# A change to a kernel

A Trainium2 kernel in raw Bass. Each change is traced through the code before it is run; then its result is given, and at the end why.

## The kernel

This version passes the check below.

~~~python
from contextlib import ExitStack
import numpy as np
import concourse.bass as bass
from concourse import mybir
F32 = mybir.dt.float32
F16 = mybir.dt.float16
I32 = mybir.dt.int32
ALU = mybir.AluOpType
ACT = mybir.ActivationFunctionType
AX_X = mybir.AxisListType.X
P = 128
BLOCK = 16
GRID_MAX = 6.0
SCALE_FLOOR = 1e-12
LN_EPS = 1e-5
EXPONENT = 0x7F800000
ROUND = 1.5 * 2.0 ** 22
TIES_DOWN = 1.0 - 2.0 ** -22
H_SHRINK = 2.0 ** -5
class Line:
    def __init__(self, sem):
        self.sem, self.count, self.queue = sem, 0, []
    def step(self, run, after=(), mark=True):
        self.count += mark
        self.queue.append((run, [m for m in after if m is not None], mark))
        return (self.sem, self.count) if mark else None
    def load(self, out, in_, sem, total, after=()):
        total[0] += 16
        self.queue.append((lambda e: e.dma_start(out, in_).then_inc(sem, 16), [m for m in after if m is not None], False))
        return (sem, total[0])
    def emit(self, engine):
        reached = {}
        for run, after, mark in self.queue:
            for sem, value in after:
                if reached.get(id(sem), 0) < value:
                    engine.wait_ge(sem, value)
                    reached[id(sem)] = value
            instruction = run(engine)
            if mark:
                instruction.then_inc(self.sem, 1)
def build(nc, x, ctx_kv, g_xattn, g_ffn, Wk, Wv, bv, Wq, bq, Wo, bo, w_gate, w_up, w_down, out):
    NBATCH, SEQ, D = x.shape
    KEYS = ctx_kv.shape[1]
    HID = w_gate.shape[0]
    KD, KH = D // P, HID // P
    TILES = SEQ // P
    NT = NBATCH * TILES
    ROWS = NBATCH * KEYS
    CT = -(-ROWS // P)
    HALF = ROWS // 2
    BANK = 512
    CHUNKS = [(c, min(BANK, HID - c)) for c in range(0, HID, BANK)]
    XBLK, HBLK = D // BLOCK, HID // BLOCK
    SLOTS = 4
    SOFT = float(D) ** -0.5
    assert D == BANK and HID % P == 0 and HALF <= BANK and 2 * HALF == ROWS
    ctx = ExitStack()
    with ctx:
        def sb(name, shape, dt=F32):
            return ctx.enter_context(nc.sbuf_tensor(name, shape, dt))
        def sem(name):
            return ctx.enter_context(nc.semaphore(name))
        wgu_hi = sb("wgu_hi", [P, KD, 2 * HID], F16)
        wgu_lo = sb("wgu_lo", [P, KD, 2 * HID], F16)
        wd = sb("wd", [P, 2 * KH * D], F16)
        wd_hi = wd[:, 0:KH * D].rearrange("p (k n) -> p k n", k=KH)
        wd_lo = wd[:, KH * D:2 * KH * D].rearrange("p (k n) -> p k n", k=KH)
        keyq = sb("keyq", [P, KD, ROWS])
        keyb = sb("keyb", [P, ROWS])
        valo = sb("valo", [P, NBATCH, D])
        ident = sb("ident", [P, P])
        neg_half = sb("neg_half", [P, TILES])
        scal = sb("scal", [P, 16])
        tanh_a, tanh_f = scal[:, 0:1], scal[:, 1:2]
        p_gu, inv_gu, h_fold, h_floor = (scal[:, i:i + 1] for i in (2, 3, 4, 5))
        p_d, inv_d, out_fold = (scal[:, i:i + 1] for i in (6, 7, 8))
        top_gu, top_d, all_gu, all_d = (scal[:, i:i + 1] for i in (9, 10, 11, 12))
        minus_round, plus_round = sb("minus_round", [P, 1]), sb("plus_round", [P, 1])
        neg_inv_gu = scal[:, 13:14]
        bias_rows = sb("bias_rows", [2 * KD, P])
        bias_cols = sb("bias_cols", [P, 2 * KD])
        bq_col, bv_col = bias_cols[:, 0:KD], bias_cols[:, KD:2 * KD]
        bqk_col = sb("bqk_col", [P, KD])
        ring = sb("ring", [P, SLOTS * TILES * D])
        SLOT = TILES * D
        def x_tile(t):
            s = (t // TILES) % SLOTS * SLOT + t % TILES * D
            return ring[:, s:s + D]
        def stage(i):
            return ring[:, i * SLOT:(i + 1) * SLOT].rearrange("p (r n) -> p r n", r=KD)
        stage_a, stage_b, w_T = stage(1), stage(2), stage(3)
        valo_raw = ring[:, 2 * SLOT:2 * SLOT + CT * D].rearrange("p (r n) -> p r n", r=CT)
        wd32 = wd[:, :].bitcast(F32)
        ctx_nat = wd32[:, 0:CT * D].rearrange("p (r n) -> p r n", r=CT)
        ctx_T = wd32[:, CT * D:CT * D + KD * ROWS].rearrange("p (k n) -> p k n", k=KD)
        vo = wd32[:, 0:KD * D].rearrange("p (k n) -> p k n", k=KD)
        arena = sb("arena", [P, 2 * KH * D])
        taken = [0]
        def cut(n):
            taken[0] += n
            assert taken[0] <= 2 * KH * D
            return arena[:, taken[0] - n:taken[0]]
        h_buf = [None, cut(HID)]
        h_q = cut(HID)
        hT = [[cut(HID // 2).bitcast(F16).rearrange("p (k n) -> p k n", k=KH) for _ in range(2)] for _ in range(2)]
        down_raw = arena[:, 0:taken[0]].rearrange("p (r n) -> p r n", r=KD)
        silu = [cut(BANK) for _ in range(2)]
        h_buf[0] = cut(HID)
        h_v, h_c = cut(HID), cut(HID)
        assert CT * D <= 2 * SLOT - HID
        h_early = {1: ring[:, 4 * SLOT - HID:4 * SLOT], 2: ring[:, 2 * SLOT:2 * SLOT + HID]}
        def h_of(t):
            return h_early[t] if t in h_early else h_buf[t % 2]
        xn1 = sb("xn1", [P, TILES, D])
        xnT = [sb(f"xnT{i}", [P, KD, P]) for i in range(2)]
        prob = sb("prob", [P, TILES, KEYS])
        probT = sb("probT", [KEYS, TILES * P])
        xwork = sb("xwork", [P, 3 * D])
        x_v, x_c, x_q = (xwork[:, i * D:(i + 1) * D] for i in range(3))
        xT = [[sb(f"xT{i}{part}", [P, KD, P], F16) for part in ("hi", "lo")] for i in range(2)]
        stats1 = sb("stats1", [P, TILES, 6])
        mv1 = sb("mv1", [P, TILES, 2])
        rstd1 = sb("rstd1", [P, TILES])
        stats2 = sb("stats2", [P, 6])
        mv2 = sb("mv2", [P, 2])
        rstd2 = sb("rstd2", [P, 1])
        neg_top = sb("neg_top", [P, TILES])
        den = sb("den", [P, TILES])
        rden = sb("rden", [P, TILES])
        x_s, x_r = sb("x_s", [P, XBLK]), sb("x_r", [P, XBLK])
        h_s, h_r = sb("h_s", [P, HBLK]), sb("h_r", [P, HBLK])
        NWB = 2 * KH * XBLK
        gu_s, gu_r = xwork[:, 0:NWB], xwork[:, NWB:2 * NWB]
        NDB = KD * HBLK
        d_s, d_r = sb("d_s", [P, NDB]), sb("d_r", [P, NDB])
        bo_rows = sb("bo_rows", [P, D])[:, :]
        bank = [ctx.enter_context(nc.psum_tensor(f"bank{i}", [P, BANK], F32)) for i in range(8)]
        gate_ps, up_ps = bank[0:2], bank[2:4]
        down_ps, att_ps = bank[4], bank[5]
        turn_ps = bank[6:8]
        pe, act, dve, pool, sp = (Line(sem(f"done_{n}")) for n in ("pe", "act", "dve", "pool", "sp"))
        loads = [0]
        def load(out_, in_, name, after=()):
            return sp.load(out_, in_, sem(name), [0], after)
        bank_free = {}
        def blocks(ap):
            return ap.rearrange("p (b k) -> p b k", k=BLOCK)
        def spread(ap):
            n = ap.shape[1]
            return ap.rearrange("p (b k) -> p b k", k=1).broadcast_to([P, n, BLOCK])
        turns, turn_banks = [0], (6, 7)
        weight_turns, weight_banks = [0], (2, 3, 4)
        def turn(sources, ready, count=turns, banks=turn_banks):
            b = banks[count[0] % len(banks)]
            count[0] += 1
            at = bank[b]
            n = sum(s.shape[0] for s in sources)
            col = 0
            for i, s in enumerate(sources):
                rows = s.shape[0]
                def run(e, s=s, rows=rows, col=col):
                    return e.transpose(at[0:s.shape[1], col:col + rows], s, ident[0:rows, 0:rows])
                done = pe.step(run, after=[ident_ready] + list(ready) + bank_free.get(b, []), mark=(i == len(sources) - 1))
                col += rows
            return b, at[:, 0:n], done
        def high_part(src, done, hi, free=(), factor=None):
            if factor is None:
                return act.step(lambda e: e.copy(hi, src), after=[done] + list(free))
            return act.step(lambda e: e.activation(hi, src, ACT.Copy, scale=factor), after=[done] + list(free))
        def low_part(b, src, high, hi, lo, free=(), factor=None):
            if factor is None:
                n = dve.step(lambda e: e.tensor_tensor(lo, src, hi, ALU.subtract), after=[high] + list(free))
            else:
                n = dve.step(lambda e: e.scalar_tensor_tensor(lo, src, factor, hi, ALU.mult, ALU.subtract), after=[high] + list(free))
            bank_free[b] = [high, n]
            return high, n
        def split(b, src, done, hi, lo, free=(), factor=None):
            return low_part(b, src, high_part(src, done, hi, free, factor), hi, lo, free, factor)
        def block_tops(src, s, after):
            return dve.step(lambda e: e.tensor_reduce(s, blocks(src), axis=AX_X, op=ALU.max, apply_absolute_value=True), after=after)
        def block_scales(s, r, floor, after):
            a = dve.step(lambda e: e.tensor_scalar(s, s, 1.0 / GRID_MAX, floor, ALU.mult, ALU.max), after=after)
            b = dve.step(lambda e: e.reciprocal(r, s), after=[a])
            return dve.step(lambda e: e.tensor_scalar(r, r, TIES_DOWN, None, ALU.mult), after=[b])
        def times_blocks(line, dst, src, s, after):
            return line.step(lambda e: e.tensor_tensor(blocks(dst), blocks(src), spread(s), ALU.mult), after=after)
        def rounding(v, c, after):
            a = dve.step(lambda e: e.tensor_scalar(c.bitcast(I32), v.bitcast(I32), EXPONENT, None, ALU.bitwise_and), after=after)
            return dve.step(lambda e: e.tensor_scalar(c, c, 1.0, ROUND, ALU.max, ALU.mult), after=[a])
        def exponents(v, c, after):
            a = dve.step(lambda e: e.tensor_scalar(c.bitcast(I32), v.bitcast(I32), EXPONENT, None, ALU.bitwise_and), after=after)
            return act.step(lambda e: e.activation(c, c, ACT.Relu, scale=ROUND, bias=minus_round[:, :]), after=[a, minus_ready])
        def round_negated(v, c, after):
            a = dve.step(lambda e: e.scalar_tensor_tensor(v, c, ROUND, v, ALU.add, ALU.add), after=after)
            return dve.step(lambda e: e.scalar_tensor_tensor(v, c, ROUND, v, ALU.add, ALU.subtract), after=[a])
        def round_to_grid(v, c, after, line=dve):
            a = line.step(lambda e: e.tensor_tensor(v, v, c, ALU.add), after=after)
            return line.step(lambda e: e.tensor_tensor(v, v, c, ALU.subtract), after=[a])
        a = pool.step(lambda e: e.memset(ident[:, :], 0.0))
        ident_ready = pool.step(lambda e: e.affine_select(
            out=ident[:, :], in_=ident[:, :], compare_op=ALU.not_equal, fill=1.0, base=0,
            pattern=[[-1, P]], channel_multiplier=1), after=[a])
        half_ready = pool.step(lambda e: e.memset(neg_half[:, :], -0.5))
        minus_ready = pool.step(lambda e: e.memset(minus_round[:, :], -ROUND))
        plus_ready = pool.step(lambda e: e.memset(plus_round[:, :], ROUND))
        ctx_rows = ctx_kv.rearrange("b s d -> (b s) d")
        whole = ROWS // P
        by_rows = lambda w: w.rearrange("(r p) d -> p r d", p=P)
        kq_loaded = [[load(at[:, r, :], w[r * P:(r + 1) * P, :], f"ld_{name}{r}") for at, w, name in ((stage_a, Wk, "wk"), (stage_b, Wq, "wq"))]
                     for r in range(KD)]
        small = [load(bias_rows[0:KD, :], bq.rearrange("(r p) -> r p", p=P), "ld_bq"),
                 load(bias_rows[KD:2 * KD, :], bv.rearrange("(r p) -> r p", p=P), "ld_bv")]
        xs_loaded = [None] * NBATCH
        x_sems = [sem(f"ld_x{i}") for i in range(SLOTS)]
        x_totals = [[0] for _ in range(SLOTS)]
        x_rows = x.rearrange("b (r p) d -> b p r d", p=P)
        out_rows = out.rearrange("b (r p) d -> b p r d", p=P)
        st_sems = [sem(f"st_x{i}") for i in range(SLOTS)]
        st_totals = [[0] for _ in range(SLOTS)]
        def load_x(b, after=()):
            s = b % SLOTS
            dst = ring[:, s * SLOT:(s + 1) * SLOT].rearrange("p (r d) -> p r d", r=TILES)
            xs_loaded[b] = sp.load(dst, x_rows[b], x_sems[s], x_totals[s], after)
        pairs = []
        for j in range(KH // 2):
            pairs += [[(0, 2 * j), (0, 2 * j + 1)], [(1, 2 * j), (1, 2 * j + 1)]]
        if KH % 2:
            pairs.append([(0, KH - 1), (1, KH - 1)])
        gu_src = (w_gate, w_up)
        gu_loaded = []
        for j, ((m0, r0), (m1, r1)) in enumerate(pairs):
            if j == 1:
                ctx_loaded = [
                    load(ctx_nat[:, 0:whole, :], ctx_rows[0:whole * P, :].rearrange("(r p) d -> p r d", p=P), "ld_ctx"),
                    load(ctx_nat[0:ROWS - whole * P, whole, :], ctx_rows[whole * P:ROWS, :], "ld_ctx_tail"),
                ]
            if j == 4:
                load_x(0)
                small += [load(bo_rows, bo.rearrange("(a d) -> a d", a=1).broadcast_to([P, D]), "ld_bo"),
                          load(tanh_a, g_xattn.rearrange("(a d) -> a d", a=1).broadcast_to([P, 1]), "ld_ga"),
                          load(tanh_f, g_ffn.rearrange("(a d) -> a d", a=1).broadcast_to([P, 1]), "ld_gf")]
            base = 2 * j * D
            if m0 == m1:
                gu_loaded.append([load(arena[:, base:base + 2 * D].rearrange("p (r d) -> p r d", r=2),
                                       by_rows(gu_src[m0])[:, r0:r0 + 2, :], f"ld_gu{j}")])
            else:
                gu_loaded.append([load(arena[:, base + i * D:base + (i + 1) * D],
                                       gu_src[m][r * P:(r + 1) * P, :], f"ld_gu{j}_{i}")
                                  for i, (m, r) in enumerate(pairs[j])])
        def copy_out(src, dst, after, b, scale=None, bias=None):
            if scale is None and bias is None:
                m = act.step(lambda e: e.copy(dst, src), after=after)
            elif bias is None:
                m = act.step(lambda e: e.mul(dst, src, scale), after=after)
            else:
                m = act.step(lambda e: e.activation(dst, src, ACT.Identity, bias=bias), after=after)
            bank_free[b] = [m]
            return m
        mm_banks = [0]
        def product(shape, pairs_, after, b=None):
            if b is None:
                b = mm_banks[0] % 2
                mm_banks[0] += 1
            at = bank[b][0:shape[0], 0:shape[1]]
            for i, (l, r) in enumerate(pairs_):
                done = pe.step(lambda e, l=l, r=r, i=i: e.matmul(at, l, r, start=(i == 0), stop=(i == len(pairs_) - 1)),
                               after=list(after) + bank_free.get(b, []), mark=(i == len(pairs_) - 1))
            return b, at, done
        def transposed(nat, ready, free):
            out_ = []
            for r in range(KD):
                b, at, done = turn([nat[:, r, k * P:(k + 1) * P] for k in range(KD)], ready)
                out_.append(copy_out(at.rearrange("p (k n) -> p k n", k=KD), w_T[:, :, r * P:(r + 1) * P], [done] + list(free), b))
            return out_
        QK_BANKS = (0, 1, 5, 4)
        def attention_setup():
            nonlocal key_ready
            qk, done = [], None
            for r in range(KD):
                for m in range(KD):
                    done = pe.step(lambda e, r=r, m=m: e.matmul(bank[QK_BANKS[m]][:, 0:D], stage_a[:, r, m * P:(m + 1) * P], stage_b[:, r, :], start=(r == 0), stop=(r == KD - 1)),
                                   after=kq_loaded[r], mark=(r == KD - 1))
                    if r == KD - 1:
                        qk.append(copy_out(bank[QK_BANKS[m]][:, 0:D], w_T[:, m, :], [done], QK_BANKS[m]))
                yield
            b, at, bias_turned = turn([bias_rows[:, :]], small[0:2])
            bias_ready = copy_out(at, bias_cols[:, :], [bias_turned], b)
            wo_loaded = load(stage_b, by_rows(Wo), "ld_wo", after=[done])
            b = mm_banks[0] % 2
            mm_banks[0] += 1
            for m in range(KD):
                for r in range(KD):
                    done = pe.step(lambda e, b=b, m=m, r=r: e.matmul(bank[b][:, m:m + 1], stage_a[:, r, m * P:(m + 1) * P], bq_col[:, r:r + 1], start=(r == 0), stop=(r == KD - 1)),
                                   after=[bias_ready] + bank_free.get(b, []), mark=(r == KD - 1))
            bqk = copy_out(bank[b][:, 0:KD], bqk_col[:, :], [done], b)
            wv_loaded = load(stage_a, by_rows(Wv), "ld_wv", after=[done])
            ctx_done = []
            for r in range(CT):
                rows = min(P, ROWS - r * P)
                b, at, done = turn([ctx_nat[0:rows, r, k * P:(k + 1) * P] for k in range(KD)], ctx_loaded)
                ctx_done.append(copy_out(at.rearrange("p (k n) -> p k n", k=KD), ctx_T[:, :, r * P:r * P + rows], [done], b))
            ctx_nat_read = done
            yield
            key = []
            for m in range(KD):
                for j in range(2):
                    b, at, done = product([P, HALF], [(w_T[:, k, m * P:(m + 1) * P], ctx_T[:, k, j * HALF:(j + 1) * HALF]) for k in range(KD)], qk + ctx_done)
                    key.append(copy_out(at, keyq[:, m, j * HALF:(j + 1) * HALF], [done], b, scale=SOFT))
                yield
            key_mm = done
            for j in range(2):
                b, at, done = product([P, HALF], [(bqk_col[:, k:k + 1].broadcast_to([P, P]), ctx_T[:, k, j * HALF:(j + 1) * HALF]) for k in range(KD)], [bqk])
                key.append(copy_out(at, keyb[:, j * HALF:(j + 1) * HALF], [done], b, scale=SOFT))
            key_ready = key
            yield
            wo_T = transposed(stage_b, [wo_loaded], [key_mm])
            wo_read = wo_T[-1]
            yield
            vo_done = []
            for m in range(KD):
                b, at, done = product([P, D], [(stage_a[:, r, m * P:(m + 1) * P], w_T[:, r, :]) for r in range(KD)], [wv_loaded] + wo_T)
                vo_done.append(copy_out(at, vo[:, m, :], [done, ctx_nat_read], b))
                yield
            load_x(1, [done])
            bo_s = dve.step(lambda e: e.tensor_scalar(bo_rows, bo_rows, tanh_a, None, ALU.mult), after=[tanhs[0], small[2]])
            b, at, done = product([P, D], [(bv_col[:, r:r + 1].broadcast_to([P, P]), w_T[:, r, :]) for r in range(KD)], [bias_ready])
            yield
            row = dve.step(lambda e, at=at: e.scalar_tensor_tensor(bo_rows, at, tanh_a, bo_rows, ALU.mult, ALU.add), after=[done, bo_s])
            bank_free[b] = [row]
            w_T_read = done
            n = 0
            for r in range(CT):
                rows = min(P, ROWS - r * P)
                b, at, done = product([rows, D], [(ctx_T[:, k, r * P:r * P + rows], vo[:, k, :]) for k in range(KD)], vo_done, 5 if r >= CT - 2 else None)
                yield
                m = dve.step(lambda e, r=r, at=at, rows=rows: e.scalar_tensor_tensor(valo_raw[0:rows, r, :], at, tanh_a[0:rows, :], bo_rows[0:rows, :], ALU.mult, ALU.add),
                             after=[done, row, w_T_read, wo_read])
                bank_free[b] = [m]
                while n < NBATCH and (n + 1) * KEYS <= r * P + rows:
                    if n < WIDE_FROM:
                        move_values(n, m)
                    else:
                        to_move.append((n, m))
                    n += 1
            setup_mm.append(done)
        def move_values(n, made):
            valo_ready[n], row = [], n * KEYS
            while row < (n + 1) * KEYS:
                q, o = divmod(row, P)
                k = min(P - o, (n + 1) * KEYS - row)
                d0 = row - n * KEYS
                valo_ready[n].append(load(valo[d0:d0 + k, n, :], valo_raw[o:o + k, q, :], f"mv_valo{n}_{q}",
                                          after=[made] + (list(wide_read.values()) if n >= WIDE_FROM else [])))
                row += k
        key_ready, valo_ready, to_move = None, {}, []
        WIDE_FROM = NBATCH - 4
        setup_mm = []
        att = {}
        def ln1_stats(b):
            st = [dve.step(lambda e, i=i: e.bn_stats(stats1[:, i, :], x_tile(b * TILES + i)), after=[xs_loaded[b]] + att.get("xn_read", [])) for i in range(TILES)]
            ag = [dve.step(lambda e, i=i: e.bn_aggr(mv1[:, i, :], stats1[:, i, :]), after=[st[i]]) for i in range(TILES)]
            a = pool.step(lambda e: e.tensor_scalar(mv1[:, :, 1], mv1[:, :, 1], LN_EPS, None, ALU.add), after=ag[-1:])
            att["rstd"] = pool.step(lambda e: e.tensor_tensor(rstd1[:, :], mv1[:, :, 1], neg_half[:, :], ALU.pow), after=[a, half_ready])
        def ln1_apply(b):
            r = att["rstd"]
            att["xn"] = [dve.step(lambda e, i=i: e.tensor_scalar(xn1[:, i, :], x_tile(b * TILES + i), mv1[:, i, 0:1], rstd1[:, i:i + 1], ALU.subtract, ALU.mult), after=[r] + att.get("xn_read", []) + [down_read.get(0)])
                         for i in range(TILES)]
            att["xn_read"] = []
            att["scores"] = []
        def att_turn(i):
            b, at, done = turn([xn1[:, i, k * P:(k + 1) * P] for k in range(KD)], [att["xn"][i]])
            att["xn_read"].append(done)
            free = att.get(("xnT_read", i % 2))
            att[("xnT", i % 2)] = copy_out(at.rearrange("p (k n) -> p k n", k=KD), xnT[i % 2][:, :, :], [done, free], b)
        def att_scores(b, i):
            for k in range(KD):
                done = pe.step(lambda e, k=k: e.matmul(att_ps[:, i * KEYS:(i + 1) * KEYS], xnT[i % 2][:, k, :], keyq[:, k, b * KEYS:(b + 1) * KEYS],
                                                       start=(k == 0), stop=(k == KD - 1)),
                               after=[att[("xnT", i % 2)]] + key_ready + bank_free.get(5, []), mark=(k == KD - 1))
            att[("xnT_read", i % 2)] = done
            att["scores"].append(done)
        def att_softmax(b):
            sc = att_ps[:, 0:TILES * KEYS].rearrange("p (i n) -> p i n", i=TILES)
            kb = keyb[:, b * KEYS:(b + 1) * KEYS].rearrange("p (a n) -> p a n", a=1).broadcast_to([P, TILES, KEYS])
            a = dve.step(lambda e: e.tensor_tensor(prob[:, :, :], sc, kb, ALU.add), after=att["scores"] + att.get("prob_read", []) + [att.get("rden")])
            bank_free[5] = [a]
            m = dve.step(lambda e: e.tensor_reduce(neg_top[:, :], prob[:, :, :], axis=AX_X, op=ALU.max, negate=True), after=[a])
            ex = [act.step(lambda e, i=i: e.activation(prob[:, i, :], prob[:, i, :], ACT.Exp, bias=neg_top[:, i:i + 1]), after=[m]) for i in range(TILES)]
            att["prob"] = ex
        def att_sums():
            s = dve.step(lambda e: e.tensor_reduce(den[:, :], prob[:, :, :], axis=AX_X, op=ALU.add), after=att["prob"])
            att["rden"] = dve.step(lambda e: e.reciprocal(rden[:, :], den[:, :]), after=[s] + att.get("x1", [])[-1:])
        def att_probT():
            for i in range(TILES):
                done = pe.step(lambda e, i=i: e.transpose(att_ps[0:KEYS, i * P:(i + 1) * P], prob[:, i, :], ident[:, :]),
                               after=att["prob"] + bank_free[5], mark=(i == TILES - 1))
            att["prob_read"] = [done]
            att["probT"] = copy_out(att_ps[0:KEYS, :], probT[:, :], [done] + att.get("probT_read", []), 5)
        def att_values(b, i, at=5):
            done = pe.step(lambda e: e.matmul(bank[at][:, 0:D], probT[:, i * P:(i + 1) * P], valo[0:KEYS, b, :], start=True, stop=True),
                           after=[att["probT"]] + valo_ready[b] + bank_free[at])
            att["probT_read"] = [done]
            xt = x_tile(b * TILES + i)
            m = dve.step(lambda e: e.scalar_tensor_tensor(xt, bank[at][:, 0:D], rden[:, i:i + 1], xt, ALU.mult, ALU.add), after=[done, att["rden"], att["xn"][i]])
            bank_free[at] = [m]
            if i == 0:
                att["x1"] = []
            att["x1"].append(m)
            x1_ready[b * TILES + i] = m
        x1_ready = {}
        def top_power(s, scaled, top, every, power, inv, after):
            a = dve.step(lambda e: e.tensor_reduce(top, s[:, 0:scaled], axis=AX_X, op=ALU.max), after=after)
            rest = dve.step(lambda e: e.tensor_reduce(every, s[:, scaled:], axis=AX_X, op=ALU.max), after=after)
            a = dve.step(lambda e: e.scalar_tensor_tensor(top, top, GRID_MAX, every, ALU.mult, ALU.max), after=[a, rest])
            m = pool.step(lambda e: e.partition_all_reduce(every, top, P, bass.bass_isa.ReduceOp.max), after=[a])
            a = dve.step(lambda e: e.tensor_scalar(power, every, 2.0 ** -30, None, ALU.max), after=[m])
            a = dve.step(lambda e: e.tensor_scalar(power.bitcast(I32), power.bitcast(I32), EXPONENT, None, ALU.bitwise_and), after=[a])
            return dve.step(lambda e: e.reciprocal(inv, power), after=[a])
        wide_read = {}
        gu_top, gu_q, gu_v, gu_split, gu_turned = {}, {}, {}, {}, {}
        def chunk(j):
            return arena[:, 2 * j * D:2 * (j + 1) * D], slice(2 * j * XBLK, 2 * (j + 1) * XBLK)
        def wide_c(j):
            i = WIDE_FROM + 2 * (j % 2)
            return valo[:, i:i + 2, :].rearrange("p a n -> p (a n)")
        def gu_tops(j):
            src, bl = chunk(j)
            gu_top[j] = block_tops(src, gu_s[:, bl], gu_loaded[j])
        def gu_power():
            a = top_power(gu_s, 2 * len(gu_v) * XBLK, top_gu, all_gu, p_gu, inv_gu, [gu_top[len(pairs) - 1]])
            dve.step(lambda e: e.tensor_scalar(neg_inv_gu, inv_gu, -1.0, None, ALU.mult), after=[a])
            dve.step(lambda e: e.tensor_scalar(h_fold, inv_gu, H_SHRINK, None, ALU.mult), after=[a])
            return dve.step(lambda e: e.tensor_scalar(h_floor, inv_gu, inv_gu, SCALE_FLOOR / H_SHRINK, ALU.mult, ALU.mult), after=[a])
        def gu_divide(j):
            src, bl = chunk(j)
            a = block_scales(gu_s[:, bl], gu_r[:, bl], SCALE_FLOOR, [gu_top[j]])
            gu_v[j] = times_blocks(pool, src, src, gu_r[:, bl], [a])
        def gu_exponents(j):
            src, bl = chunk(j)
            gu_v[j] = exponents(src, wide_c(j), [gu_v[j], wide_read.get(j % 2)])
        def gu_round(j):
            src, bl = chunk(j)
            gu_v[j] = wide_read[j % 2] = round_negated(src, wide_c(j), [gu_v[j]])
            gu_q[j] = times_blocks(pool, src, src, gu_s[:, bl], [gu_v[j]])
        def gu_turn(n):
            j, i = divmod(n, 2)
            src = arena[:, n * D:(n + 1) * D]
            b, at, gu_turned[j] = turn([src[:, k * P:(k + 1) * P] for k in range(KD)], [gu_q[j]], weight_turns, weight_banks)
            m, r = pairs[j][i]
            cols = slice(m * HID + r * P, m * HID + (r + 1) * P)
            at = at.rearrange("p (k n) -> p k n", k=KD)
            in_banks.append((b, at, high_part(at, gu_turned[j], wgu_hi[:, :, cols], [p_ready], neg_inv_gu), (m, r)))
        def gu_low():
            while in_banks:
                b, at, high, (m, r) = in_banks.pop(0)
                cols = slice(m * HID + r * P, m * HID + (r + 1) * P)
                gu_split[(m, r)] = low_part(b, at, high, wgu_hi[:, :, cols], wgu_lo[:, :, cols], [p_ready], neg_inv_gu)
        in_banks = []
        d_top, d_v, d_q, d_split, d_turned = {}, {}, {}, [], {}
        def down_load():
            for r in range(KD):
                last = ((r + 1) * HID - 1) // (2 * D)
                d_loaded[r] = load(down_raw[:, r, :], w_down[r * P:(r + 1) * P, :], f"ld_wd{r}", after=[gu_turned[last]])
        d_loaded = {}
        def down_tops(r):
            d_top[r] = block_tops(down_raw[:, r, :], d_s[:, r * HBLK:(r + 1) * HBLK], [d_loaded[r]])
        def down_power():
            a = top_power(d_s, len(d_v) * HBLK, top_d, all_d, p_d, inv_d, [d_top[KD - 1]])
            a = dve.step(lambda e: e.tensor_scalar(out_fold, p_gu, p_gu, 1.0 / H_SHRINK, ALU.mult, ALU.mult), after=[a])
            return dve.step(lambda e: e.tensor_scalar(out_fold, out_fold, p_d, tanh_f, ALU.mult, ALU.mult), after=[a, tanhs[1]])
        def down_c(r):
            return xn1[:, :, :].rearrange("p i n -> p (i n)")[:, 0:HID] if r == 0 else (h_c, h_v)[r % 2]
        def down_divide(r):
            bl = slice(r * HBLK, (r + 1) * HBLK)
            a = block_scales(d_s[:, bl], d_r[:, bl], SCALE_FLOOR, [d_top[r]])
            d_v[r] = times_blocks(pool, down_raw[:, r, :], down_raw[:, r, :], d_r[:, bl], [a])
        def down_exponents(r):
            c = down_c(r)
            free = att["xn_read"] if r == 0 else [down_read.get(r - 2), gu_turned[len(pairs) - 1]]
            a = exponents(down_raw[:, r, :], c, [d_v[r]] + free)
            d_v[r] = act.step(lambda e: e.activation(c, c, ACT.Identity, bias=plus_round[:, :]), after=[a, plus_ready])
        def down_round(r):
            src, c = down_raw[:, r, :], down_c(r)
            a = down_read[r] = round_to_grid(src, c, [d_v[r]], (dve, pool)[r % 2])
            d_q[r] = times_blocks(pool, src, src, d_s[:, r * HBLK:(r + 1) * HBLK], [a])
        down_read = {}
        down_turns, down_turn_banks = [0], (4, 6, 7)
        def groups():
            return [range(k, min(k + 4, KH)) for k in range(0, KH, 4)]
        def down_turn(r, g):
            ks = groups()[g]
            b, at, done = turn([down_raw[:, r, k * P:(k + 1) * P] for k in ks], [d_q[r]], down_turns, down_turn_banks)
            d_split.extend(split(b, at.rearrange("p (k n) -> p k n", k=len(ks)), done,
                                 wd_hi[:, ks[0]:ks[-1] + 1, r * P:(r + 1) * P], wd_lo[:, ks[0]:ks[-1] + 1, r * P:(r + 1) * P], setup_mm, factor=inv_d))
            d_turned[(r, g)] = done
        ff = {}
        def x_stats(t):
            a = dve.step(lambda e: e.bn_stats(stats2[:, :], x_tile(t)), after=[x1_ready[t]])
            a = dve.step(lambda e: e.bn_aggr(mv2[:, :], stats2[:, :]), after=[a])
            a = pool.step(lambda e: e.tensor_scalar(mv2[:, 1:2], mv2[:, 1:2], LN_EPS, None, ALU.add), after=[a])
            ff["rstd"] = pool.step(lambda e: e.tensor_tensor(rstd2[:, :], mv2[:, 1:2], neg_half[:, 0:1], ALU.pow), after=[a, half_ready])
        def x_scales(t):
            a = dve.step(lambda e: e.tensor_scalar(x_v, x_tile(t), mv2[:, 0:1], rstd2[:, 0:1], ALU.subtract, ALU.mult),
                         after=[ff["rstd"], ff.get("xq"), gu_q[len(pairs) - 1]])
            ff["x_r"] = block_scales(x_s[:, :], x_r[:, :], SCALE_FLOOR, [block_tops(x_v, x_s[:, :], [a])])
        def x_divide():
            a = times_blocks(dve, x_v, x_v, x_r[:, :], [ff["x_r"]])
            ff["x_c"] = rounding(x_v, x_c, [a])
        def x_round():
            a = round_to_grid(x_v, x_c, [ff["x_c"]])
            ff["xq"] = times_blocks(pool, x_q, x_v, x_s[:, :], [a, ff.get("xq_read")])
        def x_turn(t):
            b, at, done = turn([x_q[:, k * P:(k + 1) * P] for k in range(KD)], [ff["xq"]])
            ff["xq_read"] = done
            free = [ff.get(("gu_mm", t - 2))]
            ff[("xT", t)] = split(b, at.rearrange("p (k n) -> p k n", k=KD), done, xT[t % 2][0][:, :, :], xT[t % 2][1][:, :, :], free)
        def gate_up(t, c, m):
            c0, n = CHUNKS[c]
            par = (t * len(CHUNKS) + c) % 2
            hi, lo = xT[t % 2]
            b = 2 * m + par
            cols = slice(m * HID + c0, m * HID + c0 + n)
            weights = [mark for r in range(c0 // P, (c0 + n) // P) for mark in gu_split[(m, r)]]
            terms = []
            for k in range(KD):
                terms += [(hi[:, k, :], wgu_hi[:, k, cols]), (hi[:, k, :], wgu_lo[:, k, cols]), (lo[:, k, :], wgu_hi[:, k, cols])]
            for i, (l, r) in enumerate(terms):
                done = pe.step(lambda e, l=l, r=r, i=i: e.matmul(bank[b][:, 0:n], l, r, start=(i == 0), stop=(i == len(terms) - 1)),
                               after=list(ff[("xT", t)]) + weights + bank_free.get(b, []), mark=(i == len(terms) - 1))
            if m == 0:
                s = act.step(lambda e: e.activation(silu[par][:, 0:n], bank[b][:, 0:n], ACT.Silu, scale=p_gu), after=[done, ff.get(("silu_read", par)), p_ready])
                bank_free[b] = [s]
                ff["silu"] = s
            else:
                ff["up"] = done
            ff[("gu_mm", t)] = done
        def hidden(t, c):
            c0, n = CHUNKS[c]
            par = (t * len(CHUNKS) + c) % 2
            free = ff.get(("h_read", 1 if t in h_early else t - 2 if t > 4 else t - 4))
            d = dve.step(lambda e: e.scalar_tensor_tensor(h_of(t)[:, c0:c0 + n], silu[par][:, 0:n], h_fold, bank[2 + par][:, 0:n], ALU.mult, ALU.mult),
                         after=[ff["up"], ff["silu"], gu_turned[len(pairs) - 1], free] + (list(d_turned.values()) if t == 3 else []) + ([m for n in valo_ready for m in valo_ready[n]] if t == 2 else []))
            bank_free[2 + par] = [d]
            ff[("silu_read", par)] = d
            ff["h"] = d
        SPLIT = 4 * P * ((KH - 1) // 4)
        PARTS = [slice(0, SPLIT), slice(SPLIT, HID)]
        def part_blocks(i):
            return slice(PARTS[i].start // BLOCK, PARTS[i].stop // BLOCK)
        def h_scales(t, i):
            h, bl = h_of(t)[:, PARTS[i]], part_blocks(i)
            a = block_tops(h, h_s[:, bl], [ff["h"], ff.get(("hq", i))])
            ff[("h_r", i)] = block_scales(h_s[:, bl], h_r[:, bl], h_floor, [a])
            ff[("h_v", i)] = times_blocks(pool, h_v[:, PARTS[i]], h, h_r[:, bl], [ff[("h_r", i)], ff.get(("hq", i))] + list(down_read.values()))
            ff[("h_read", t)] = ff[("h_v", i)]
        def h_rounding(i):
            ff[("h_c", i)] = rounding(h_v[:, PARTS[i]], h_c[:, PARTS[i]], [ff[("h_v", i)]])
        def h_round(i):
            a = round_to_grid(h_v[:, PARTS[i]], h_c[:, PARTS[i]], [ff[("h_c", i)]])
            ff[("hq", i)] = times_blocks(pool, h_q[:, PARTS[i]], h_v[:, PARTS[i]], h_s[:, part_blocks(i)], [a, ff.get(("hq_read", i))] + list(d_turned.values()))
        def h_turn(t, g):
            ks = groups()[g]
            i = int(ks[0] * P >= SPLIT)
            b, at, done = turn([h_q[:, k * P:(k + 1) * P] for k in ks], [ff[("hq", i)]])
            free = [ff.get(("down_mm", t - 2))] + list(d_turned.values())
            ff[("hT", t, g)] = split(b, at.rearrange("p (k n) -> p k n", k=len(ks)), done,
                                     hT[t % 2][0][:, ks[0]:ks[-1] + 1, :], hT[t % 2][1][:, ks[0]:ks[-1] + 1, :], free)
            ff[("hq_read", i)] = done
        def down(t, g):
            hi, lo = hT[t % 2]
            for k in groups()[g]:
                for i, (l, r) in enumerate([(hi[:, k, :], wd_hi[:, k, :]), (hi[:, k, :], wd_lo[:, k, :]), (lo[:, k, :], wd_hi[:, k, :])]):
                    done = pe.step(lambda e, l=l, r=r, k=k, i=i: e.matmul(down_ps[:, :], l, r, start=(k == 0 and i == 0), stop=(k == KH - 1 and i == 2)),
                                   after=list(ff[("hT", t, g)]) + d_split + bank_free.get(4, []), mark=(k == KH - 1 and i == 2))
            ff[("down_mm", t)] = done
        def finish(t):
            xt = x_tile(t)
            m = dve.step(lambda e: e.scalar_tensor_tensor(xt, down_ps[:, :], out_fold, xt, ALU.mult, ALU.add), after=[ff[("down_mm", t)]])
            bank_free[4] = [m]
            b = t // TILES
            s = b % SLOTS
            stored[b] = sp.load(out_rows[b][:, t % TILES, :], xt, st_sems[s], st_totals[s], [m])
            if t % TILES == TILES - 1 and b + SLOTS < NBATCH:
                load_x(b + SLOTS, [stored[b]])
        stored = {}
        tanhs = []
        setup = attention_setup()
        def setup_steps(n):
            for _ in range(n):
                next(setup, None)
        def down_step(r):
            if r < KD:
                down_divide(r)
            if 0 <= r - 1 < KD:
                down_exponents(r - 1)
            if 0 <= r - 2 < KD:
                down_round(r - 2)
        NPAIR = len(pairs)
        p_ready, turned = None, 0
        PIECES = [2, 2, 1, 2, 2, 1, 2, 2, 2, 1, 1, 1, 1, 0]
        SCORES_AT, VALUES_AT = 6, 11
        for j, pieces in enumerate(PIECES):
            if j == 3:
                tanhs += [act.step(lambda e: e.activation(tanh_a, tanh_a, ACT.Tanh), after=[small[3]]),
                          act.step(lambda e: e.activation(tanh_f, tanh_f, ACT.Tanh), after=[small[4]])]
            gu_low()
            if j < NPAIR:
                for i in range(3 * j, min(3 * j + 3, NPAIR)):
                    gu_tops(i)
                if 3 * j < NPAIR <= 3 * j + 3:
                    p_ready = gu_power()
                gu_divide(j)
            if 0 <= j - 1 < NPAIR:
                gu_exponents(j - 1)
            if 0 <= j - 2 < NPAIR:
                gu_round(j - 2)
            if p_ready is not None:
                for _ in weight_banks:
                    if turned < 2 * min(j - 2, NPAIR):
                        gu_turn(turned)
                        turned += 1
            if turned >= 12 and not d_loaded:
                down_load()
            if j == 3:
                ln1_stats(0)
            if j == 4:
                ln1_apply(0)
            if 0 <= j - SCORES_AT < TILES:
                att_turn(j - SCORES_AT)
            if j == VALUES_AT:
                for i, at in enumerate((5, 6, 7, 5)):
                    att_values(0, i, at)
            if j == VALUES_AT + 1:
                x_stats(0)
                gu_low()
                x_scales(0)
                x_divide()
                x_round()
            setup_steps(pieces)
            if 0 <= j - SCORES_AT < TILES:
                att_scores(0, j - SCORES_AT)
            if j == SCORES_AT + TILES - 1:
                att_softmax(0)
            if 10 <= j:
                down_tops(j - 10)
            if j >= VALUES_AT + 1:
                down_step(j - VALUES_AT - 1)
            if j == SCORES_AT + TILES:
                att_sums()
                att_probT()
        gu_low()
        while turned < 2 * NPAIR:
            gu_turn(turned)
            turned += 1
            gu_low()
        x_turn(0)
        down_power()
        down_step(2)
        def attention_part(t, at):
            b, s = t // TILES + 1, t % TILES
            if b >= NBATCH:
                return
            step = (s, at)
            if step == (0, "d stats"):
                ln1_stats(b)
            elif step == (0, "d apply"):
                ln1_apply(b)
            elif step == (0, "a3"):
                att_turn(0)
            elif step == (0, "a4"):
                att_scores(b, 0)
                att_turn(1)
            elif step == (1, "a1"):
                att_scores(b, 1)
                att_turn(2)
            elif step == (1, "a2"):
                att_scores(b, 2)
                att_turn(3)
            elif step == (1, "a3"):
                att_scores(b, 3)
            elif step == (1, "d soft"):
                att_softmax(b)
            elif step == (2, "a1"):
                att_sums()
                att_probT()
            elif step == (2, "a2"):
                att_values(b, 0)
            elif step == (2, "a3"):
                att_values(b, 1)
            elif step == (2, "a4"):
                att_values(b, 2)
            elif step == (3, "a1"):
                att_values(b, 3)
        def down_turn_row(r):
            for g in range(len(groups())):
                down_turn(r, g)
        def early_slot(t):
            gate_up(t, 0, 0)
            x_stats(t + 1)
            attention_part(t, "d stats")
            attention_part(t, "a1")
            if t == 0:
                setup_steps(1)
            if t == 1:
                down_step(KD)
            gate_up(t, 0, 1)
            x_scales(t + 1)
            hidden(t, 0)
            if t == 0:
                setup_steps(2)
                for n, made in to_move:
                    move_values(n, made)
            attention_part(t, "d apply")
            attention_part(t, "a2")
            gate_up(t, 1, 0)
            x_divide()
            x_round()
            if t == 1:
                down_step(KD + 1)
            if t == 2:
                down_turn_row(3)
            gate_up(t, 1, 1)
            hidden(t, 1)
            if t == 1:
                down_turn_row(1)
            if t == 2:
                h_scales(0, 0)
                h_scales(0, 1)
            gate_up(t, 2, 0)
            if t > 0:
                x_turn(t + 1)
            gate_up(t, 2, 1)
            if t == 0:
                x_turn(t + 1)
            hidden(t, 2)
            if t == 0:
                down_turn_row(0)
                down_step(3)
            if t == 1:
                down_turn_row(2)
            attention_part(t, "a3")
            attention_part(t, "a4")
            attention_part(t, "d soft")
            if t == 2:
                h_rounding(0)
                h_round(0)
                h_rounding(1)
                h_round(1)
        def catch_up_slot(t):
            gate_up(t, 0, 0)
            x_stats(t + 1)
            h_scales(1, 0)
            attention_part(t, "a1")
            h_turn(0, 0)
            h_scales(1, 1)
            load_x(3, [ff[("h_read", 1)]])
            gate_up(t, 0, 1)
            x_scales(t + 1)
            hidden(t, 0)
            h_turn(0, 1)
            gate_up(t, 1, 0)
            x_divide()
            h_turn(0, 2)
            h_rounding(0)
            h_round(0)
            h_scales(2, 0)
            x_round()
            gate_up(t, 1, 1)
            hidden(t, 1)
            h_rounding(1)
            h_round(1)
            h_scales(2, 1)
            load_x(2, [ff[("h_read", 2)]])
            down(0, 0)
            h_turn(1, 0)
            gate_up(t, 2, 0)
            h_turn(1, 1)
            h_rounding(0)
            h_round(0)
            gate_up(t, 2, 1)
            hidden(t, 2)
            h_turn(1, 2)
            h_rounding(1)
            h_round(1)
            down(0, 1)
            x_turn(t + 1)
            down(0, 2)
            finish(0)
            h_scales(3, 0)
            h_turn(2, 0)
            down(1, 0)
            h_turn(2, 1)
            h_scales(3, 1)
            h_rounding(0)
            down(1, 1)
            h_turn(2, 2)
            h_round(0)
            down(1, 2)
        def full_slot(t):
            more = t + 1 < NT
            gate_up(t, 0, 0)
            finish(t - 3)
            h_rounding(1)
            h_round(1)
            if more:
                x_stats(t + 1)
            attention_part(t, "d stats")
            attention_part(t, "a1")
            gate_up(t, 0, 1)
            if more:
                x_scales(t + 1)
            hidden(t, 0)
            attention_part(t, "d apply")
            attention_part(t, "a2")
            gate_up(t, 1, 0)
            if more:
                x_divide()
            h_turn(t - 1, 0)
            if more:
                x_round()
            gate_up(t, 1, 1)
            hidden(t, 1)
            h_turn(t - 1, 1)
            h_scales(t, 0)
            gate_up(t, 2, 0)
            h_turn(t - 1, 2)
            gate_up(t, 2, 1)
            hidden(t, 2)
            attention_part(t, "a3")
            h_scales(t, 1)
            h_rounding(0)
            down(t - 2, 0)
            if more:
                x_turn(t + 1)
            h_round(0)
            down(t - 2, 1)
            attention_part(t, "a4")
            attention_part(t, "d soft")
            down(t - 2, 2)
        for t in range(NT):
            (early_slot if t < 3 else catch_up_slot if t == 3 else full_slot)(t)
        h_rounding(1)
        finish(NT - 3)
        h_round(1)
        down(NT - 2, 0)
        h_turn(NT - 1, 0)
        down(NT - 2, 1)
        h_turn(NT - 1, 1)
        down(NT - 2, 2)
        h_turn(NT - 1, 2)
        finish(NT - 2)
        for g in range(len(groups())):
            down(NT - 1, g)
        finish(NT - 1)
        block = ctx.enter_context(nc.Block())
        @block.sync
        def _(e):
            sp.emit(e)
            for s, total in zip(st_sems, st_totals):
                e.wait_ge(s, total[0])
        @block.scalar
        def _(e):
            act.emit(e)
        @block.vector
        def _(e):
            dve.emit(e)
        @block.gpsimd
        def _(e):
            pool.emit(e)
        @block.tensor
        def _(e):
            pe.emit(e)
_INS = ["x", "ctx_1024", "g_xattn", "g_ffn", "L0_xattn_Wk", "L0_xattn_Wv", "L0_xattn_bv", "L0_xattn_Wq", "L0_xattn_bq",
        "L0_xattn_Wo", "L0_xattn_bo", "L0_ffn_w_gate", "L0_ffn_w_up", "L0_ffn_w_down"]
def kernel(**inputs):
    import concourse.bacc as _bacc
    from concourse.bass_utils import run_bass_kernel_spmd as _run
    nc = _bacc.Bacc("TRN2", target_bir_lowering=False, num_devices=1)
    arrays, args = {}, []
    for name in _INS:
        a = np.ascontiguousarray(inputs[name])
        arrays[f"in_{name}_dram"] = a
        args.append(nc.dram_tensor(f"in_{name}_dram", a.shape, mybir.dt.from_np(a.dtype), kind="ExternalInput").ap())
    args.append(nc.dram_tensor("out_dram", inputs["x"].shape, F32, kind="ExternalOutput").ap())
    build(nc, *args)
    r = _run(nc, [arrays], core_ids=[0])
    return r.results[0]["out_dram"]
~~~

## The check

Each version is built for the chip and then run in the instruction-level simulator with its race detector on. The run must end, and the outputs must be finite and agree with the reference within bounds. A version can fail by a data race, a semaphore race, a deadlock, NaN or inf, wrong values, a read of memory that it has not written, or a refusal by the build. The simulator fills memory that was never written with NaN and refuses most reads of bytes that still belong to an earlier tile.

## Change 1, to the kernel above

~~~diff
--- before.py
+++ after.py
@@ -331,7 +331,7 @@
             n = 0
             for r in range(CT):
                 rows = min(P, ROWS - r * P)
-                b, at, done = product([rows, D], [(ctx_T[:, k, r * P:r * P + rows], vo[:, k, :]) for k in range(KD)], vo_done, 5 if r >= CT - 2 else None)
+                b, at, done = product([rows, D], [(ctx_T[:, k, r * P:r * P + rows], vo[:, k, :]) for k in range(KD)], vo_done, {CT - 2: 5, CT - 1: 4}.get(r))
                 yield
                 m = dve.step(lambda e, r=r, at=at, rows=rows: e.scalar_tensor_tensor(valo_raw[0:rows, r, :], at, tanh_a[0:rows, :], bo_rows[0:rows, :], ALU.mult, ALU.add),
                              after=[done, row, w_T_read, wo_read])
@@ -597,7 +597,7 @@
                 down_round(r - 2)
         NPAIR = len(pairs)
         p_ready, turned = None, 0
-        PIECES = [2, 2, 1, 2, 2, 1, 2, 2, 2, 1, 1, 1, 1, 0]
+        PIECES = [5, 1, 1, 1, 1, 1, 2, 2, 2, 1, 1, 1, 1, 1]
         SCORES_AT, VALUES_AT = 6, 11
         for j, pieces in enumerate(PIECES):
             if j == 3:
@@ -612,6 +612,8 @@
                 gu_divide(j)
             if 0 <= j - 1 < NPAIR:
                 gu_exponents(j - 1)
+            if j == SCORES_AT + TILES:
+                att_softmax(0)
             if 0 <= j - 2 < NPAIR:
                 gu_round(j - 2)
             if p_ready is not None:
@@ -636,11 +638,11 @@
                 x_scales(0)
                 x_divide()
                 x_round()
+            if j == VALUES_AT + 2:
+                x_turn(0)
             setup_steps(pieces)
             if 0 <= j - SCORES_AT < TILES:
                 att_scores(0, j - SCORES_AT)
-            if j == SCORES_AT + TILES - 1:
-                att_softmax(0)
             if 10 <= j:
                 down_tops(j - 10)
             if j >= VALUES_AT + 1:
@@ -648,14 +650,7 @@
             if j == SCORES_AT + TILES:
                 att_sums()
                 att_probT()
-        gu_low()
-        while turned < 2 * NPAIR:
-            gu_turn(turned)
-            turned += 1
-            gu_low()
-        x_turn(0)
-        down_power()
-        down_step(2)
+        assert turned == 2 * NPAIR
         def attention_part(t, at):
             b, s = t // TILES + 1, t % TILES
             if b >= NBATCH:
@@ -696,11 +691,14 @@
                 down_turn(r, g)
         def early_slot(t):
             gate_up(t, 0, 0)
+            if t == 0:
+                gu_low()
             x_stats(t + 1)
-            attention_part(t, "d stats")
             attention_part(t, "a1")
             if t == 0:
                 setup_steps(1)
+                down_power()
+            attention_part(t, "d stats")
             if t == 1:
                 down_step(KD)
             gate_up(t, 0, 1)
@@ -710,6 +708,7 @@
                 setup_steps(2)
                 for n, made in to_move:
                     move_values(n, made)
+                down_step(2)
             attention_part(t, "d apply")
             attention_part(t, "a2")
             gate_up(t, 1, 0)
~~~

### Trace

1. The hunks, in order.
   - `product(...)`: the last value product (r = CT-1) moves from bank 5 to bank 4; r = CT-2 stays on 5.
   - `PIECES`: setup steps move to the front, and j=13 gets 1 instead of 0.
   - `att_softmax(0)`: from the end of j=9 to j=10, before `gu_round` (bank 5, prob).
   - `x_turn(0)`: into j=13, before `setup_steps` (banks 6/7, xT[0]).
   - After the loop: `gu_low`, the `while` loop, `down_power` and `down_step(2)` go; an assert comes.
   - `early_slot`: `gu_low` after `gate_up(0,0,0)`, `down_power` after `setup_steps(1)`, "d stats" later, `down_step(2)` after the value moves.

2. Sizes. Shapes are not printed, but the code constrains them. D = 512, so KD = 4. `stage` views a slot of TILES*D columns as KD rows, and four tiles are used, so TILES = 4. `gate_up(t, 2, ..)` and three groups put KH at 9 to 12. `x_scales(0)` at j=12 needs `gu_q[len(pairs) - 1]`, which `gu_round(j - 2)` makes for pair 10 at most, so KH ≤ 11. The odd-KH branch and the leftover `gu_low()` after the loop point to KH = 11, with HID = 1408 and NPAIR = 11. Then `CT * D <= 2 * SLOT - HID` gives CT ≤ 5. CT = 5 is the working value; others are tried below.

3. Does the new assert hold? `p_ready` is set at j=3 (9 < 11 ≤ 12). Turns are limited by `2 * min(j - 2, NPAIR)`: 2 at j=3, 4 at j=4, up to 22 at j=13, with three tries per trip for two turns. 22 = 2*11, so the assert holds and the removed `while` had no work left.

4. Does the front-loaded setup break an order? Cumulative steps are 5, 6, 7, 8, 9, 10, 12, and so on, equal to the old count from j=4 to j=12. Step 5 at j=0 needs `small[0:2]`, `ctx_loaded` and `kq_loaded`, all created before the loop. Its banks are QK_BANKS, bank 0 and banks 6/7; the weight turns begin at j=3 and take `bank_free` from the QK copies. `tanhs[0]` is first used at step 16 (j=8) and is created at j=3. Every wait names a mark that already exists when it is queued, so the order of building is a valid order of running and no cycle can form.

5. Does the moved softmax lose bank 5? `att_scores(0, 3)` ends j=9. Nothing between it and `att_softmax(0)` at j=10 touches bank 5. `att_sums` and `att_probT` still follow at the end of j=10, and `bank_free[5] = [a]` guards the transposes.

6. Is `x_turn(0)` at j=13 early for its data? `ff["xq"]` is made at j=12. Banks 6/7 carry `bank_free` from `att_values(0, i, at)` at j=11. `xT[0]` has no earlier reader.

7. `down_power` reads `d_s` with `len(d_v) * HBLK`. Rows 0 and 1 are divided at j=12 and j=13, so `len(d_v)` is 2. `down_step(2)`, which scales row 2, still comes later. `inv_d` has no explicit wait in `high_part`; it rests on `d_q[0]`, which waits for `down_round(0)` on VectorE, queued behind `down_power`. The Trainium skill's PSUM page says that VectorE's queue is strict FIFO, and that chain keeps its sequence.

8. Now bank 4, which has a new user. By trip: j=12 brings the cumulative steps to 20, which is the r=3 product on bank 5. j=13 runs step 21: first the VectorE evacuation of r=3, then the r=4 product with `b = 4`. Its waits are `vo_done` and `bank_free.get(4, [])`.

9. Who holds bank 4 at that moment? `weight_turns` with `weight_banks = (2, 3, 4)` gives turn n the bank at n % 3. Turn 17 (j=11) has 17 % 3 = 2, so bank 4. Turns 18 and 19 (j=12) take banks 2 and 3. Turns 20 and 21 (j=13) take banks 4 and 2. In the loop body, `gu_turn(turned)` stands before `setup_steps(pieces)`, so at j=13 bank 4 holds turn 20 when the product is queued.

10. Has `bank_free[4]` been updated for turn 20? For a weight turn only `low_part` writes it: `bank_free[b] = [high, n]`. Turn 20 only appends to `in_banks`; its `low_part` runs in the next `gu_low()`. The `gu_low()` at the top of j=13 precedes the turn, and the removed post-loop call is now in `early_slot(0)`. So `bank_free[4]` still names turn 17's two reads, done long before. The product does not wait for turn 20's readers.

11. Could another wait order it? Turn 20's ScalarE read is `high_part(at, gu_turned[j], wgu_hi..., [p_ready], neg_inv_gu)`, and it waits for `gu_turned[10]`, marked at the end of turn 20 and then replaced by turn 21's mark. TensorE work after turn 20 is turn 21 (waiting on `gu_q[10]` and turn 18's reads), `x_turn(0)` (waiting on `xq` and `bank_free` of 6 or 7), then the product. None of these waits names the ScalarE read of turn 20. TensorE may therefore write bank 4 while ScalarE reads it. The skill's PSUM page says that such an access from two engines to one bank and quadrant is not arbitrated but raises a collision.

12. The VectorE side is worse. The `low_part` of turn 20 is queued in `early_slot(0)`, after `down_tops(3)` and `down_step(1)`. Nothing makes the product wait for it, so the subtraction can take value-product numbers in place of the transposed weight and leave `wgu_lo` for (0, 10) wrong. The r=4 evacuation comes later in VectorE's queue.

13. Does the finding hang on CT = 5? With CT = 4 the r=3 product goes to bank 4 at step 20 (j=12), its evacuation is at step 21 (j=13), and turn 20 writes bank 4 before that evacuation is queued, waiting only on turn 17's marks: the same missing order in the other direction. With CT = 3 the product lands at j=11 behind turn 17, whose `gu_low` is not yet called. The fault stays.

14. Remaining places. `gate_up(0, 0, 0)` uses bank 0 and weight rows 0 to 3, all split by then. `gate_up(0, 0, 1)` uses bank 2 after the moved `gu_low`. `gu_split[(0, 10)]` is first asked for in chunk 2, after that call. `ln1_stats(1)` finds `load_x(1)` queued at step 16. Setup finishes in `setup_steps(1)` of slot 0, so `setup_mm` and `to_move` are full before their users. These close.

15. Weighing: the faults share one cause, a stale `bank_free[4]` for turn 20. The unordered TensorE write against the ScalarE and VectorE reads of bank 4 exists on every schedule and is met as a race before any output is compared; wrong low-part weights would be its consequence. The forecast is a data race on PSUM bank 4.

Verdict before the run: it fails with a data race (chance of passing: 4 in 100).

### Result

The version failed with a data race.

~~~text
PsumBankConflict: PSUM bank conflict (core 0): PE WRITE(bank4) and the earlier Activation READ(bank4) both use PSUM bank 4, partitions 0-31, and nothing orders them: the earlier instruction is Activation instruction #72 and engine PE is only synchronized with Activation instructions through #71.
Prior Instruction I-334 : ACT Activation wait:S[done_pe]>=71 out=[dt.float16@wgu_hi_set+1280:[[11264, 128], [2816, 4], [1, 128]]] in=[dt.float32@bank4_set:[[512, 128], [1, 512]], 0, dt.float32@scal_set+13:[[16, 128], [1, 1]], 0] func=ActivationFunctionType.Copy  update:S[done_act]++1
Current Instruction I-4937 :  PE Matmult out=[dt.float32@bank4_set:[[512, 104], [1, 512]]] in=[dt.float32@wd_set:[[5632, 128], [1, 512]], dt.float32@wd_set+3072:[[5632, 128], [1, 104]]] start_tensor_calc=True stop_tensor_calc=False tile_size=(128, 128) tile_position=(0, 0) 
~~~

## Trying a fix

Steps 10 and 11 found this. Activation #72 (I-334) writes `wgu_hi` at 1280 = 10*128: turn 20's high part. I-4937's 104 rows are the r=4 product; PE has seen only #71. The repair needs a released bank: `mm_banks`, at 19, gives bank 1.

~~~diff
--- before.py
+++ after.py
@@ -332,5 +332,5 @@
             for r in range(CT):
                 rows = min(P, ROWS - r * P)
-                b, at, done = product([rows, D], [(ctx_T[:, k, r * P:r * P + rows], vo[:, k, :]) for k in range(KD)], vo_done, {CT - 2: 5, CT - 1: 4}.get(r))
+                b, at, done = product([rows, D], [(ctx_T[:, k, r * P:r * P + rows], vo[:, k, :]) for k in range(KD)], vo_done, {CT - 2: 5}.get(r))
                 yield
                 m = dve.step(lambda e, r=r, at=at, rows=rows: e.scalar_tensor_tensor(valo_raw[0:rows, r, :], at, tanh_a[0:rows, :], bo_rows[0:rows, :], ALU.mult, ALU.add),
~~~

Bank 1 last held the r=1 product, whose evacuation is queued at step 19 and stands in `bank_free[1]`. The r=4 evacuation comes in `setup_steps(1)` of slot 0, before `gate_up(0, 1, 0)` takes bank 1. Bank 4 then passes from turn 20 to `down_turn` with the later `gu_low` recorded. The risk is the parity of `mm_banks`, or a second fault in the moved `down_power` or `down_step(2)`; both orders close when recounted. Chance of passing: 88 in 100.

The patched version passed the check.

The run confirms that the new race is gone and that the other moved work passes with it; no hunk was tested alone, and the patched version was not run on a chip. The patch cures the fault and adds no wait beyond bank 1's own. It gives up bank 4 for the last product and keeps the rest of the change. The choice rests on the `mm_banks` count.

## Why change 1 failed

The rule that decides comes from the code and the message: a new writer of a bank and quadrant must be ordered after the last readers of that bank and quadrant on other engines. Before the change r=4 used bank 5, outside `weight_banks`, and it was queued in `setup_steps(1)` of slot 0, after the post-loop `gu_low()`; either one protects it from turn 20.

A chip is exposed too: the PSUM page says that a TensorE write against a ScalarE read in one bank and quadrant is not arbitrated when the two fall together and mostly gives the reader wrong data. Whether they overlap in time was not tried.

The trace in hindsight. Steps 9 and 10 decided it, and step 11 names the very pair in the message.

Step 2's shapes were inferred, since none are printed. The message settles those that matter to the fault: 11264 = 4·2816 gives HID = 1408 and KH = 11, and offset 3072 = 5·512 + 4·128 gives CT = 5, so step 13's other values do not arise.

Step 12's second victim, the VectorE subtraction, is not in the message. It is out of reach in the patched version, where the product no longer writes bank 4. The wrong low-part weights that the step foresaw were not observed.

To carry over. When a product is moved to a PSUM bank that another rotation uses, and the free marks of that bank are set by a deferred call, check that this call precedes the new writer in build order. Otherwise the writer waits on the marks of an older tenant, and, with no barrier between, only another wait can order it.
